# A change to a kernel

A Trainium2 kernel in raw Bass. Each change is traced through the code before it is run; then its result is given, and at the end why.

## The inputs

From the reference program:

~~~python
kernel_name = 'mk_seq_postln_d1_jaxref_r4_702da6'
_drawn_inputs = setup_inputs
def setup_inputs(seed: int=0):
    np.random.seed(seed)
    _w = jnp.asarray
    def _L0_attn_setup():
        import jax, jax.numpy as jnp
        import numpy as np
        B, T, D = (4, 512, 256)
        def ste_sign(x):
            return jax.lax.stop_gradient(jnp.sign(x) - x) + x
        key = jax.random.key(seed)
        kx, kq, kk, kv = jax.random.split(key, 4)
        return {'x': jax.random.normal(kx, (B, T, D), dtype=jnp.float32), 'bv_q': jax.random.normal(kq, (D,), dtype=jnp.float32) * 0.02, 'bv_k': jax.random.normal(kk, (D,), dtype=jnp.float32) * 0.02, 'bv_v': jax.random.normal(kv, (D,), dtype=jnp.float32) * 0.02}
    _L0_attn_in = _L0_attn_setup()
    def _L0_ffn_setup():
        import math
        import jax, jax.numpy as jnp
        import numpy as np
        CAPACITY_FACTOR = 1.25
        key = jax.random.key(seed)
        ks = jax.random.split(key, 5)
        B, S, H, F, E = (4, 1024, 256, 256, 32)
        scale_in = 1.0 / math.sqrt(H)
        scale_mid = 1.0 / math.sqrt(F)
        return {'x': jax.random.normal(ks[0], (B, S, H), dtype=jnp.float32), 'w_router': jax.random.normal(ks[1], (H, E), dtype=jnp.float32) * scale_in, 'w_gate': jax.random.normal(ks[2], (E, H, F), dtype=jnp.float32) * scale_in, 'w_up': jax.random.normal(ks[3], (E, H, F), dtype=jnp.float32) * scale_in, 'w_down': jax.random.normal(ks[4], (E, F, H), dtype=jnp.float32) * scale_mid}
    _L0_ffn_in = _L0_ffn_setup()
    _d = {'L0_attn_x': _L0_attn_in['x'], 'L0_attn_bv_q': _L0_attn_in['bv_q'], 'L0_attn_bv_k': _L0_attn_in['bv_k'], 'L0_attn_bv_v': _L0_attn_in['bv_v'], 'L0_ffn_w_router': _L0_ffn_in['w_router'], 'L0_ffn_w_gate': _L0_ffn_in['w_gate'], 'L0_ffn_w_up': _L0_ffn_in['w_up'], 'L0_ffn_w_down': _L0_ffn_in['w_down']}
    _x0 = _d['L0_attn_x']
    _d['L0_attn_x'] = jax.random.normal(jax.random.fold_in(jax.random.key(seed), 1), (4, 2048, 256), dtype=_x0.dtype)
    del _x0
    return _d
def setup_inputs(seed=0):
    import zlib
    import numpy as np
    out = dict(_drawn_inputs(seed))
    spreads = {}
    factors = {}
    for name, (base, spread) in spreads.items():
        noise = np.random.default_rng([zlib.crc32(name.encode()), seed]).standard_normal(out[name].shape)
        drawn = base * np.exp(spread * noise) if base else spread * noise
        out[name] = jnp.asarray(drawn.astype(out[name].dtype))
    for name, factor in factors.items():
        out[name] = (out[name] * factor).astype(out[name].dtype)
    return out
~~~

## The kernel

This version passes the check below. Parts that the changes do not touch are left out, as marked.

~~~python
from contextlib import ExitStack
import numpy as np
import concourse.bass as bass
from concourse import mybir
ALU = mybir.AluOpType
ACT = mybir.ActivationFunctionType
AX_X = mybir.AxisListType.X
F32 = mybir.dt.float32
F32R = mybir.dt.float32r
BF16 = mybir.dt.bfloat16
U32 = mybir.dt.uint32
P = 128
EPS = 1e-5
MASKED = -30000.0
SKIP = 65536.0
NOBODY = 1 << 20
GT = 4
GQ = GT * P
WRING = 5
SB = 4
PV = SB
SUM = {0: (4, 4), 1: (10, 13), 2: (25, 25), 3: (41, 41)}
STATS = {3: 3, 0: 7, 1: 16, 2: 26}
NORM = {3: (6, 6, 7, 7), 0: (11, 11, 12, 13), 1: (21, 22, 23, 23), 2: (29, 31, 31, 31)}
TURN = {3: 6, 0: 11, 1: 20, 2: 30}
COPY = {3: 8, 0: 16, 1: 27, 2: 33}
ROUTE = {3: 8, 0: 15, 1: 25, 2: 31}
PICK = {3: 9, 0: 19, 1: 27, 2: 34}
COUNT = {3: 9, 0: 18, 1: 27, 2: 34}
EXPS = {3: 12, 0: 20, 1: 29, 2: 38}
PLACE = {3: 12, 0: 23, 1: 31, 2: 38}
GATE = {3: (13, 16), 0: (20, 21), 1: (28, 30), 2: (38, 39)}
AHEAD = (0, 1)
SIGN = {2: 3, 3: 19, 0: 27, 1: 32}
PREP = {2: 3, 3: 16, 0: 25, 1: 34}
QUERY = {2: 6, 3: 19, 0: 30, 1: 39}
KEY = {1: (1, 4), 2: (10, 10), 3: (20, 22), 0: (37, 38)}
VHIGH = {2: 13, 3: 27, 0: 33, 1: 39}
def kernel_body(nc, x, bv_q, bv_k, bv_v, w_router, w_gate, w_up, w_down, out):
    B, T, D = x.shape
    E, _, F = w_gate.shape
    NT = B * T // P
    NG = T // GQ
    DC, FC = D // P, F // P
    N_TOK = B * T
    CAP = -(-5 * N_TOK // (4 * E))
    ROW = D + 2
    CT = -(-CAP // P)
    CFULL = CAP // P
    CREST = CAP - CFULL * P
    SLOTS = E * CAP
    ZR = 2
    assert NG == 4 and DC == 2 and FC == 2 and NT == 64 and CREST > 0 and E == 32
    STEPS = [(g, j) for g in range(NG) for j in range(GT * g + GT)]
    OFF = [0, 4, 12, 24]
    NS = len(STEPS)
    END = [OFF[g] + GT * g + GT for g in range(NG)]
    U = 4
    assert (E - 4) % U == 0
    out_rows = out.rearrange("b t d -> (b t) d")
    buf = nc.dram_tensor("expert_rows", [SLOTS, ROW], F32)
    buf_rows = buf.ap()
    with ExitStack() as ctx:
        def sb(name, shape, dt):
            return ctx.enter_context(nc.sbuf_tensor(name, shape, dt))
        def sem(name):
            return ctx.enter_context(nc.semaphore(name))
        ps = ctx.enter_context(nc.psum_tensor("ps", [P, 8, 512], F32))
        ident = sb("ident", [P, P], F32)
        identb = sb("identb", [P, P], BF16)
        tri = sb("tri", [P, P], BF16)
        onesb = sb("onesb", [P, P], BF16)
        maskb = sb("maskb", [P, P], BF16)
        iota_d = sb("iota_d", [P, GT, E], F32)
# ... lines 75 to 87 left out
        k_t = sb("k_t", [P, DC, T], BF16)
        a_buf = sb("a_buf", [P, 3 * FC * CAP], F32)
        hl_ring = sb("hl_ring", [P, 2, WRING, GQ], F32R)
        res_even = sb("res", [P, GT, D], F32)
        stats = sb("stats", [P, 2, GT, 6], F32)
        mv = sb("mv", [P, GT, 2], F32)
        small = sb("small", [P, 8, GT], F32)
        xrow = sb("xrow", [P, 2, GT, ROW], F32)
        alone = sb("alone", [P, 2, GT, D], F32)
        x1_t = sb("x1_t", [P, DC, GQ], F32)
        top = sb("top", [P, GT], F32)
        cand = sb("cand", [P, GT, E], F32)
        topd = sb("topd", [P, GT], F32)
        hot = sb("hot", [P, GT, E], BF16)
        below = sb("below", [P, GT, E], F32)
        sg = sb("sg", [P, 2, GT, E], F32)
        quot = sb("quot", [P, GT, E], F32)
        pm = sb("pm", [P, GT, E], F32)
        hots = sb("hots", [P, E], F32)
        seen = sb("seen", [P, E], BF16)
        rt = sb("rt", [P, 6, GT], F32)
        slot = sb("slot", [P, 2, GT], U32)
        raw = xall[:, 0:6 * U, :].rearrange("p (s k) f -> p s k f", k=6)
        w_h, w_l = (v_hl[:, n, 0:4 * 2, :].rearrange("p (s k) f -> p s k f", s=2) for n in range(2))
        r_flat = hl_ring[:, :, :, :].rearrange("p a r t -> p (a r t)")
        XN = DC * CAP
        x_h, x_l = (r_flat[:, n * 2 * XN:(n + 1) * 2 * XN].rearrange("p (s k t) -> p s k t", s=2, t=CAP)
                    for n in range(2))
        HN = FC * CAP
        act_s = a_buf[:, 0:HN].rearrange("p (k t) -> p k t", k=FC)
        act_h = a_buf[:, HN:3 * HN].rearrange("p (s k t) -> p s k t", s=2, t=CAP)
        xs = sb("xs", [P, U, CT, ROW], F32)
        zero = xs[:, 0, :, :].rearrange("p a w -> p (a w)")[:, 0:ZR * ROW]
        RO = CT * ROW
# ... lines 122 to 160 left out
        route_step = sem("route_step")
        hot_ready = sem("hot_ready")
        below_ready = sem("below_ready")
        sg_ready = sem("sg_ready")
        counts_done = sem("counts_done")
        pos_read = sem("pos_read")
        seen_ready = sem("seen_ready")
        gate_step = sem("gate_step")
        gate_ready = sem("gate_ready")
        slot_ready = sem("slot_ready")
# ... lines 171 to 194 left out
        os_out = [sem(f"os_out{i}") for i in range(2)]
        def atleast(eng, s, value, settle=False):
            if isinstance(value, int) and value <= 0:
                return
            if settle and not isinstance(value, int):
                value = eng.to_reg(value)
                eng.wait_ge(consts, 10)
            eng.wait_ge(s, value)
        block = ctx.enter_context(nc.Block())
        M0, M1 = 6, 7
        RN = 8
        def cols(k):
            g, j = STEPS[k]
            return g, j, max(0, j - GT * g) * P
        @block.sync
        def _(sp):
            def load_x(b, q):
                src = x[b, q * GQ:(q + 1) * GQ, :].rearrange("(i p) d -> p i d", p=P)
                sp.dma_start(xall[:, bass.ds(b * (T // P) + GT * q, GT), :], src).then_inc(x_in[q], 16)
# ... lines 214 to 225 left out
            def store_alone(G, par):
                atleast(sp, alone_ready, G + 1)
                dst = out_rows[bass.ds(G * GQ, GQ), :].rearrange("(i p) d -> p i d", p=P)
                sp.dma_start(dst, alone[:, par, :, :]).then_inc(alone_out[par], 16)
# ... lines 230 to 235 left out
            def load_raw(e, s):
                for n, w in enumerate((w_gate, w_up, w_down)):
                    sp.dma_start(raw[:, s, 2 * n:2 * n + 2, :],
                                 w[e].rearrange("(c p) f -> p c f", p=P)).then_inc(raw_in[s], 16)
            def load_xs(e, s):
                rows = buf_rows[bass.ds(e * CAP, CAP), :]
                sp.dma_start(xs[:, s, 0:CFULL, :],
                             rows[0:CFULL * P, :].rearrange("(i p) w -> p i w", p=P)).then_inc(xs_in[s], 16)
                sp.dma_start(xs[0:CREST, s, CFULL, :], rows[CFULL * P:CAP, :]).then_inc(xs_in[s], 16)
            last = (B - 1) * NG
            for s in range(U):
# ... lines 247 to 267 left out
        def _(pool):
# ... lines 269 to 274 left out
            g_.memset(identb[:, :], 0.0).then_inc(consts_step, 1)
            g_.memset(tri[:, :], 1.0).then_inc(consts_step, 1)
            g_.memset(maskb[:, :], 0.0).then_inc(consts_step, 1)
            g_.memset(onesb[:, :], 1.0).then_inc(consts, 1)
            g_.memset(mhalf[:, :], -0.5).then_inc(consts, 1)
            g_.memset(mone[:, :], -1.0).then_inc(consts, 1)
# ... lines 281 to 293 left out
            def values_signed(b, q):
                atleast(pool, x_in[q], (b + 1) * 16, settle=True)
                atleast(pool, v_ready, b * NG + q, settle=True)
                g_.tensor_tensor(v_f32, xall[:, bass.ds(b * (T // P) + GT * q, GT), :],
                                 bv_row[:, :].unsqueeze(1).broadcast_to([P, GT, D]), ALU.mult).then_inc(vs_ready, 1)
            def values_low(b, q):
                sl = slice(GT * q, GT * q + GT)
                atleast(pool, vh_ready, b * NG + q + 1, settle=True)
                g_.tensor_tensor(v_hl[:, 1, sl, :], v_f32, v_hl[:, 0, sl, :].bitcast(F32), ALU.subtract)\
                    .then_inc(v_ready, 1)
            def rstd(G, par):
# ... lines 305 to 308 left out
                var = mv[:, :, 1]
                g_.tensor_scalar(small[:, 0, :], var, EPS, None, ALU.add).then_inc(rstd_step, 1)
                g_.tensor_tensor(small[:, 6, :], mv[:, :, 0], mone[:, :], ALU.mult).then_inc(rstd_step, 1)
                atleast(pool, rstd_step, base + 2, settle=True)
                g_.tensor_tensor(small[:, 1, :], small[:, 0, :], mhalf[:, :], ALU.pow).then_inc(rstd_step, 1)
                atleast(pool, rstd_step, base + 3, settle=True)
                g_.tensor_tensor(small[:, 7, :], small[:, 6, :], small[:, 1, :], ALU.mult).then_inc(rstd_step, 1)
                g_.tensor_tensor(small[:, 2, :], var, small[:, 1, :], ALU.mult).then_inc(rstd_step, 1)
                atleast(pool, rstd_step, base + 5, settle=True)
                g_.tensor_tensor(small[:, 3, :], small[:, 2, :], small[:, 1, :], ALU.mult).then_inc(rstd_step, 1)
                atleast(pool, rstd_step, base + 6, settle=True)
                g_.tensor_scalar(small[:, 4, :], small[:, 3, :], EPS / 4, None, ALU.add).then_inc(rstd_step, 1)
                atleast(pool, rstd_step, base + 7, settle=True)
                g_.tensor_tensor(small[:, 5, :], small[:, 4, :], mhalf[:, :], ALU.pow).then_inc(rstd_step, 1)
            def rows_alone(G, half, par):
                atleast(pool, rstd_step, G * RN + RN, settle=True)
                atleast(pool, x1_ready, (G + 1) * GT, settle=True)
                atleast(pool, alone_out[par], half * 16, settle=True)
                g_.tensor_tensor(alone[:, par, :, :], xrow[:, par, :, 0:D],
                                 small[:, 5, :].unsqueeze(2).broadcast_to([P, GT, D]), ALU.mult)\
                    .then_inc(alone_ready, 1)
                g_.tensor_copy(xrow[:, par, :, D + 1].bitcast(U32), tok[:, :]).then_inc(tok_step, 1)
                atleast(pool, tok_step, G * 2 + 1, settle=True)
                g_.tensor_scalar(tok[:, :], tok[:, :], float(GQ), None, ALU.add).then_inc(tok_step, 1)
                atleast(pool, tok_step, G * 2 + 2, settle=True)
            def scatter(G, par):
                atleast(pool, gate_ready, G + 1, settle=True)
                atleast(pool, slot_ready, G + 1, settle=True)
                for i in range(GT):
                    g_.indirect_dma_start(
                        out=buf_rows, out_offset=bass.IndirectOffsetOnAxis(ap=slot[:, par, i:i + 1], axis=0),
                        in_=xrow[:, par, i, :], in_offset=None, bounds_check=SLOTS - 1,
                        oob_is_err=False).then_inc(scattered[par], 16)
            def batch(b, first, last):
                n = b * NG
                if not first:
                    rstd(n - 1, 1)
                    rows_alone(n - 1, 2 * b - 1, 1)
                rstd(n, 0)
                values_signed(b, 2)
                values_low(b, 2)
                rows_alone(n, 2 * b, 0)
                if not first:
                    scatter(n - 1, 1)
                rstd(n + 1, 1)
                values_signed(b, 3)
                if first:
                    pool.wait_ge(zero_out, 16 * (SLOTS // (P * ZR)))
                rows_alone(n + 1, 2 * b, 1)
                scatter(n, 0)
                rstd(n + 2, 0)
                values_low(b, 3)
                if not last:
                    values_signed(b + 1, 0)
                rows_alone(n + 2, 2 * b + 1, 0)
                scatter(n + 1, 1)
                if not last:
                    values_low(b + 1, 0)
                    values_signed(b + 1, 1)
                scatter(n + 2, 0)
                if not last:
                    values_low(b + 1, 1)
# ... lines 371 to 380 left out
            last = (B - 1) * NG
            def numbers(R, n):
                e, p = R * U + n, n % 2
                atleast(pool, xs_in[n % U], 32 * (R + n // U + 1), settle=True)
                if n // 2 > 1 or not isinstance(R, int) or R > 0:
                    atleast(pool, os_out[p], 16 * CT * (R * (U // 2) + n // 2 - 1), settle=True)
                for t, rows in ((slice(0, CFULL), P), (slice(CFULL, CT), CREST)):
                    g_.tensor_copy(ids[0:rows, n % U, t], xs[0:rows, n % U, t, D + 1].bitcast(U32))\
                        .then_inc(ids_half, 1)
                atleast(pool, ids_half, 2 * e + 2, settle=True)
                pool.sem_inc(ids_ready, 1)
            def second_rstd(R, n):
                e, p = R * U + n, n % 2
                atleast(pool, zmv_ready, (e + 1) * CT, settle=True)
                g_.tensor_scalar(zrs[:, p, 0, :], zmv[:, p, :, 1], EPS / 4, None, ALU.add).then_inc(zr_step, 1)
                g_.tensor_tensor(zrs[:, p, 3, :], zmv[:, p, :, 0], mone[:, 0:CT], ALU.mult).then_inc(zr_step, 1)
                atleast(pool, zr_step, 3 * e + 2, settle=True)
                g_.tensor_tensor(zrs[:, p, 1, :], zrs[:, p, 0, :], mhalf[:, 0:CT], ALU.pow)\
                    .then_inc(zr_step, 1)
                atleast(pool, zr_step, 3 * e + 3, settle=True)
                g_.tensor_tensor(zrs[:, p, 2, :], zrs[:, p, 3, :], zrs[:, p, 1, :], ALU.mult)\
                    .then_inc(zrs_ready, 1)
            def store(R, n, tiles=range(CT)):
                e, p = R * U + n, n % 2
                atleast(pool, ids_ready, e + 1, settle=True)
                for t in tiles:
                    atleast(pool, os_ready, e * CT + t + 1, settle=True)
                    rows = P if t < CFULL else CREST
                    g_.indirect_dma_start(
                        out=out_rows, out_offset=bass.IndirectOffsetOnAxis(ap=ids[0:rows, n % U, t:t + 1], axis=0),
                        in_=o_s[0:rows, p, t, :], in_offset=None, bounds_check=N_TOK - 1,
                        oob_is_err=False).then_inc(os_out[p], 16)
            rstd(last + 3, 1)
            rows_alone(last + 3, 2 * B - 1, 1)
# ... lines 415 to 417 left out
            def turn(R, n):
                if n >= 3:
                    store(R, n - 3, range(1))
                if n >= 2:
                    second_rstd(R, n - 2)
                numbers(R, n)
                if n >= 3:
                    store(R, n - 3, range(1, CT))
# ... lines 426 to 431 left out
            RL = (E - 4) // U
# ... lines 433 to 443 left out
        def _(act):
            s_ = nc.scalar
            act.wait_ge(consts, 10)
            s_.activation(spare[:, :], spare[:, :], ACT.Sigmoid).then_inc(table_ready, 1)
            act.wait_ge(small_in, 64)
            s_.activation(bsgn[:, :, :], bvec[:, :, :], ACT.Sign).then_inc(bsgn_ready, 1)
            s_.activation(bv_row[:, :], bv_row[:, :], ACT.Sign).then_inc(bsgn_ready, 1)
            act.wait_ge(bsgn_ready, 2)
            def signs(b, q):
                act.wait_ge(x_in[q], (b + 1) * 16)
                atleast(act, sgn_turned, b * NG + q)
                s_.activation(sgn[:, :, :], xall[:, bass.ds(b * (T // P) + GT * q, GT), :], ACT.Sign)\
                    .then_inc(sgn_ready, 1)
            def values_high(b, q):
                act.wait_ge(vs_ready, b * NG + q + 1)
                atleast(act, pv_done, (b - 1) * NS + OFF[3] + GT * q + GT)
                s_.activation(v_hl[:, 0, GT * q:GT * q + GT, :], v_f32, ACT.Copy).then_inc(vh_ready, 1)
            def keys(b, q, c):
                n = b * NG + q
                act.wait_ge(qt_ready, n + 1)
                s_.activation(k_t[:, c, q * GQ:(q + 1) * GQ], q_t[:, c, q * GQ:(q + 1) * GQ], ACT.Copy,
                              scale=qk_sgn[:, c:c + 1]).then_inc(kt_ready, 1)
            def weights(b, k):
                g, j, lo = cols(k)
                n = b * NS + k
                act.wait_ge(scores_ready, n + 1)
                atleast(act, pv_done, n - WRING + 1)
                s_.activation(hl_ring[:, 0, k % WRING, lo:GQ], ps[:, k % SB, lo:GQ], ACT.Sigmoid, scale=0.25)\
                    .then_inc(ah_ready, 1)
                s_.activation(ps[:, k % SB, lo:GQ], ps[:, k % SB, lo:GQ], ACT.Sigmoid, scale=0.25)\
                    .then_inc(a_ready, 1)
            def normalise(G, turn, par, tiles=range(GT)):
                act.wait_ge(rstd_step, G * RN + 4)
                atleast(act, scattered[par], turn * 16 * GT)
                for i in tiles:
                    s_.activation(xrow[:, par, i, 0:D], res[par][:, i, :], ACT.Identity,
                                  bias=small[:, 7, i:i + 1], scale=small[:, 1, i:i + 1]).then_inc(x1_ready, 1)
            def copy_x1t(G):
                act.wait_ge(x1_turned, G + 1)
                atleast(act, logits_done, G)
                for c in range(DC):
                    s_.activation(x1_t[:, c, :], ps[:, M0 + c, :], ACT.Copy).then_inc(x1t_ready, 1)
            def gates(G):
                act.wait_ge(below_ready, G + 1)
                atleast(act, gate_ready, G)
                s_.activation(sg[:, 0, :, :], below[:, :, :], ACT.Sigmoid).then_inc(sg_ready, 1)
                s_.activation(sg[:, 1, :, :], below[:, :, :], ACT.Sigmoid, scale=-1.0).then_inc(sg_ready, 1)
            def high_weights(R, n):
                e, s, p = R * U + n, n % U, n % 2
                act.wait_ge(raw_in[s], 48 * (R + n // U + 1))
                atleast(act, gu_done, FC * (e - 1))
                atleast(act, wl_ready, e - 1)
                s_.activation(w_h[:, p, :, :], raw[:, s, 0:4, :], ACT.Copy).then_inc(wh_ready, 1)
            def batch(b, first, last):
                for k in range(NS):
                    weights(b, k)
                    for g in (3, 0, 1, 2):
                        if g == 3 and first:
                            continue
                        bb = b - 1 if g == 3 else b
                        turn = 2 * b + {3: -1, 0: 0, 1: 0, 2: 1}[g]
                        for i in range(GT):
                            if k == NORM[g][i]:
                                normalise(bb * NG + g, turn, g % 2, range(i, i + 1))
                        if k == COPY[g]:
                            copy_x1t(bb * NG + g)
                        if k == EXPS[g]:
                            gates(bb * NG + g)
                    if first and k == 3:
                        values_high(0, 1)
                    for q in range(NG):
                        for c in range(DC):
                            if k == KEY[q][c] and not (q == 0 and last):
                                keys(b + 1 if q == 0 else b, q, c)
                        if q in AHEAD and last:
                            continue
                        bb = b + 1 if q in AHEAD else b
                        if k == SIGN[q]:
                            signs(bb, q)
                        if k == VHIGH[q]:
                            values_high(bb, q)
                    if last and k in (NS - 4, NS - 2):
                        act.wait_ge(pv_done, (B - 1) * NS + OFF[3] + 2 * GT)
                        high_weights(0, (k - NS + 4) // 2)
# ... lines 528 to 540 left out
            act.wait_ge(table_ready, 1)
            s_.activation(spare[:, :], spare[:, :], ACT.Silu).then_inc(table_ready, 1)
            def high_x(R, n):
                e, p = R * U + n, n % 2
                act.wait_ge(xs_turned, e + 1)
                atleast(act, gu_done, FC * (e - 1))
                atleast(act, xl_ready, e - 1)
                s_.activation(x_h[:, p, :, :], ps[:, 0:DC, 0:CAP], ACT.Copy).then_inc(xh_ready, 1)
            def silu(R, n, f):
                e = R * U + n
                act.wait_ge(gu_done, FC * e + f + 1)
                atleast(act, h_ready, FC * (e - 1) + f + 1)
                s_.activation(act_s[:, f, :], ps[:, 2 + 2 * f, 0:CAP], ACT.Silu).then_inc(silu_ready, 1)
            def second_norm(R, n):
                e, p = R * U + n, n % 2
                act.wait_ge(zrs_ready, e + 1)
                atleast(act, os_out[p], 16 * CT * (R * (U // 2) + n // 2))
                for t in range(CT):
                    rows = P if t < CFULL else CREST
                    s_.activation(o_s[0:rows, p, t, :], z[0:rows, p, t, :], ACT.Identity,
                                  bias=zrs[0:rows, p, 2, t:t + 1], scale=zrs[0:rows, p, 1, t:t + 1])\
                        .then_inc(os_ready, 1)
            def turn(R, n, ahead=True):
                if ahead and n >= 1:
                    high_weights(R, n + 1)
                silu(R, n, 0)
                if ahead:
                    high_x(R, n + 1)
                if n >= 2:
                    second_norm(R, n - 2)
                silu(R, n, 1)
# ... lines 572 to 579 left out
            RL = (E - 4) // U
# ... lines 581 to 585 left out
        def _(pe):
            mm = nc.tensor.matmul
            def keep_warm(n, bank=0, moving=q_t[:, 0, 0:GQ]):
                for _ in range(n):
                    mm(ps[:, bank, 0:moving.shape[-1]], onesb[:, :], moving, start=True, stop=True)
# ... lines 591 to 624 left out
            def turn_signs(b, q):
                n = b * NG + q
                pe.wait_ge(sgn_ready, n + 1)
                o = ps[:, M1, :].bitcast(BF16).rearrange("p (c t) -> p c t", c=DC)
                for c in range(DC):
                    for i in range(GT):
                        last = nc.tensor.transpose(o[:, c, i * P:(i + 1) * P], sgn[:, i, c * P:(c + 1) * P],
                                                   identb[:, :])
                last.then_inc(sgn_turned, 1)
            def turn_x1(G, par):
                for i in range(GT):
                    pe.wait_ge(x1_ready, G * GT + i + 1)
                    for c in range(DC):
                        last = nc.tensor.transpose(ps[:, M0 + c, i * P:(i + 1) * P],
                                                   xrow[:, par, i, c * P:(c + 1) * P], ident[:, :])
                last.then_inc(x1_turned, 1)
            def router(G):
                pe.wait_ge(x1t_ready, DC * (G + 1))
                for i in range(GT):
                    for c in range(DC):
                        last = mm(ps[:, M0, i * E:(i + 1) * E], x1_t[:, c, i * P:(i + 1) * P], w_r[:, c, :],
                                  start=(c == 0), stop=(c == DC - 1))
                last.then_inc(logits_done, 1)
            def counts(G):
                pe.wait_ge(hot_ready, G + 1)
                pe.wait_ge(seen_ready, G + 1)
                for i in range(GT):
                    o = ps[:, M0, i * E:(i + 1) * E]
                    mm(o, tri[:, :], hot[:, i, :], start=True, stop=False)
                    for h in range(i):
                        mm(o, onesb[:, :], hot[:, h, :], start=False, stop=False)
                    last = mm(o, onesb[:, :], seen[:, :], start=False, stop=True)
                last.then_inc(counts_done, 1)
            def batch(b, first, last):
                for k in range(NS):
                    if k + SB < NS:
                        scores(b, k + SB)
                    elif not last:
                        scores(b + 1, k + SB - NS)
                    values(b, k)
                    for g in (3, 0, 1, 2):
                        if g == 3 and first:
                            continue
                        G = (b - 1 if g == 3 else b) * NG + g
                        if k == TURN[g]:
                            prepared = b * NG + 2 + sum(PREP[q] < k for q in (2, 3, 0, 1))
                            if last:
                                prepared = min(prepared, B * NG)
                            atleast(pe, pos_read, G)
                            pe.wait_ge(qt_ready, prepared)
                            turn_x1(G, g % 2)
                        if k == ROUTE[g]:
                            router(G)
                        if k == COUNT[g]:
                            counts(G)
                    for q in range(NG):
                        if k == PREP[q] and not (q in AHEAD and last):
                            bb = b + 1 if q in AHEAD else b
                            atleast(pe, qt_ready, bb * NG + q)
                            turn_signs(bb, q)
# ... lines 685 to 691 left out
            for k in range(SB):
                scores(0, k)
            keep_warm(2, bank=M0)
            batch(0, True, False)
            for b in range(1, B - 1):
                batch(b, False, False)
            batch(B - 1, False, True)
            G = B * NG - 1
            pe.wait_ge(al_ready, B * NS)
            keep_warm(14)
            pe.wait_ge(pos_read, G)
            turn_x1(G, 1)
            router(G)
            keep_warm(6)
            counts(G)
            keep_warm(44)
            def turn_x(R, n):
                e, s = R * U + n, n % U
                pe.wait_ge(xs_in[s], 32 * (R + n // U + 1))
                atleast(pe, xh_ready, e)
                atleast(pe, xl_ready, e)
                for c in range(DC):
                    for t in range(CT):
                        m = P if t < CFULL else CREST
                        last = nc.tensor.transpose(ps[:, c, t * P:t * P + m], xs[0:m, s, t, c * P:(c + 1) * P],
                                                   ident[0:m, 0:m])
                last.then_inc(xs_turned, 1)
            def gate_up(R, n, f):
                e, p = R * U + n, n % 2
                if f == 0:
                    pe.wait_ge(wl_ready, e + 1)
                    pe.wait_ge(xh_ready, e + 1)
                    pe.wait_ge(xl_ready, e + 1)
                atleast(pe, h_ready, FC * (e - 1) + f + 1)
                for u in range(2):
                    o = ps[:, 2 + 2 * f + u, 0:CAP]
                    for c in range(DC):
                        wh = w_h[:, p, 2 * u + c, f * P:(f + 1) * P]
                        wl = w_l[:, p, 2 * u + c, f * P:(f + 1) * P]
                        mm(o, wh, x_h[:, p, c, :], start=(c == 0), stop=False)
                        mm(o, wh, x_l[:, p, c, :], start=False, stop=False)
                        last = mm(o, wl, x_h[:, p, c, :], start=False, stop=(c == DC - 1))
                last.then_inc(gu_done, 1)
            def down(R, n):
                e, s, p = R * U + n, n % U, n % 2
                pe.wait_ge(h_ready, FC * (e + 1))
                pe.wait_ge(raw_in[s], 48 * (R + n // U + 1))
                atleast(pe, z_step, e * CT)
                for t in range(CT):
                    m = P if t < CFULL else CREST
                    o = ps[0:m, 6 + t // 2, (t % 2) * D:(t % 2 + 1) * D]
                    for f in range(FC):
                        last = mm(o, act_h[:, p, f, t * P:t * P + m], raw[:, s, 4 + f, :], start=(f == 0),
                                  stop=(f == FC - 1))
                    last.then_inc(y_done, 1)
            def turn(R, n, ahead=True):
                gate_up(R, n, 0)
                if ahead:
                    turn_x(R, n + 1)
                if n >= 1:
                    down(R, n - 1)
                gate_up(R, n, 1)
            pe.wait_ge(below_ready, B * NG)
            pe.wait_ge(pos_read, B * NG)
            turn_x(0, 0)
            keep_warm(8, bank=M0)
            turn(0, 0)
            turn(0, 1)
            with pe.Fori(0, (E - 4) // U) as R:
                for n in range(2, 2 + U):
                    turn(R, n)
            RL = (E - 4) // U
            turn(RL, 2)
            turn(RL, 3, ahead=False)
            down(RL, 3)
        @block.vector
        def _(dve):
            v_ = nc.vector
            dve.wait_ge(bsgn_ready, 1)
            v_.tensor_tensor(qk_sgn[:, :], bsgn[:, 0, :], bsgn[:, 1, :], ALU.mult).then_inc(qksgn_ready, 1)
            v_.memset(seen[:, :], 0.0).then_inc(seen_ready, 1)
            dve.wait_ge(qksgn_ready, 1)
            dve.wait_ge(consts, 10)
            def queries(b, q):
                n = b * NG + q
                dve.wait_ge(sgn_turned, n + 1)
                o = ps[:, M1, :].bitcast(BF16).rearrange("p (c t) -> p c t", c=DC)
                v_.tensor_copy(q_t[:, :, q * GQ:(q + 1) * GQ], o).then_inc(qt_ready, 1)
            def low(b, k):
                g, j, lo = cols(k)
                n = b * NS + k
                r = k % WRING
                dve.wait_ge(ah_ready, n + 1)
                dve.wait_ge(a_ready, n + 1)
                atleast(dve, pv_done, n - WRING + 1)
                v_.tensor_tensor(hl_ring[:, 1, r, lo:GQ], ps[:, k % SB, lo:GQ],
                                 hl_ring[:, 0, r, lo:GQ].bitcast(F32), ALU.subtract).then_inc(al_ready, 1)
            def residual(G, i, done, par):
                dve.wait_ge(pv_done, done)
                atleast(dve, x1_ready, (G - 1) * GT)
                v_.tensor_tensor(res[par][:, i:i + 2, :], ps[:, PV + i // 2, :].rearrange("p (i d) -> p i d", d=D),
                                 xall[:, bass.ds(G * GT + i, 2), :], ALU.add).then_inc(res_ready, 2)
            def row_statistics(G, i, par):
                dve.wait_ge(res_ready, G * GT + i + 2)
                for t in (i, i + 1):
                    v_.bn_stats(stats[:, par, t, :], res[par][:, t, :]).then_inc(stats_step, 1)
            def statistics(G, par):
                row_statistics(G, GT - 2, par)
                dve.wait_ge(stats_step, (G + 1) * GT)
                atleast(dve, rstd_step, G * RN, settle=True)
                for i in range(GT):
                    v_.bn_aggr(mv[:, i, :], stats[:, par, i, :]).then_inc(mv_ready, 1)
            SN = 7
            def pick(G, part):
                base = G * SN
                if part == 0:
                    dve.wait_ge(logits_done, G + 1)
                    logits = ps[:, M0, 0:GT * E].rearrange("p (i e) -> p i e", e=E)
                    v_.tensor_reduce(top[:, :], logits, AX_X, ALU.max).then_inc(route_step, 1)
                    dve.wait_ge(route_step, base + 1)
                    atleast(dve, sg_ready, 2 * G)
                    v_.tensor_tensor(below[:, :, :], logits, top[:, :].unsqueeze(2).broadcast_to([P, GT, E]),
                                     ALU.subtract).then_inc(below_ready, 1)
                    return
                dve.wait_ge(below_ready, G + 1)
                v_.scalar_tensor_tensor(out=cand[:, :, :], in0=below[:, :, :], scalar=0.0, in1=iota_d[:, :, :],
                                        op0=ALU.is_equal, op1=ALU.mult).then_inc(route_step, 1)
                dve.wait_ge(route_step, base + 2)
                v_.tensor_reduce(topd[:, :], cand[:, :, :], AX_X, ALU.max).then_inc(route_step, 1)
                dve.wait_ge(route_step, base + 3)
                v_.tensor_tensor(hot[:, :, :], iota_d[:, :, :],
                                 topd[:, :].unsqueeze(2).broadcast_to([P, GT, E]), ALU.is_equal)\
                    .then_inc(hot_ready, 1)
            def place(G, par):
                base = G * SN + 3
                dve.wait_ge(counts_done, G + 1)
                v_.tensor_tensor(pm[:, :, :], hot[:, :, :],
                                 ps[:, M0, 0:GT * E].rearrange("p (i e) -> p i e", e=E), ALU.mult)\
                    .then_inc(pos_read, 1)
                v_.tensor_reduce(hots[:, :], hot[:, :, :].rearrange("p i e -> p e i"), AX_X, ALU.add)\
                    .then_inc(route_step, 1)
                dve.wait_ge(pos_read, G + 1)
                v_.tensor_reduce(rt[:, 0, :], pm[:, :, :], AX_X, ALU.add).then_inc(route_step, 1)
                dve.wait_ge(route_step, base + 1)
                v_.tensor_tensor(seen[:, :], seen[:, :], hots[:, :], ALU.add).then_inc(seen_ready, 1)
                dve.wait_ge(route_step, base + 2)
                v_.tensor_scalar(rt[:, 1, :], rt[:, 0, :], CAP + 0.5, SKIP, ALU.is_gt, ALU.mult)\
                    .then_inc(route_step, 1)
                v_.scalar_tensor_tensor(out=rt[:, 2, :], in0=topd[:, :], scalar=-float(CAP), in1=rt[:, 0, :],
                                        op0=ALU.mult, op1=ALU.add).then_inc(route_step, 1)
                dve.wait_ge(route_step, base + 4)
                v_.scalar_tensor_tensor(out=slot[:, par, :], in0=rt[:, 2, :], scalar=E * CAP - 1.0, in1=rt[:, 1, :],
                                        op0=ALU.add, op1=ALU.add).then_inc(slot_ready, 1)
            def gate(G, par, part):
                if part == 0:
                    dve.wait_ge(sg_ready, 2 * G + 2)
                    v_.reciprocal(quot[:, :, :], sg[:, 1, :, :]).then_inc(gate_step, 1)
                    dve.wait_ge(gate_step, 3 * G + 1)
                    v_.scalar_tensor_tensor(out=quot[:, :, :], in0=quot[:, :, :], scalar=2.0, in1=sg[:, 0, :, :],
                                            op0=ALU.mult, op1=ALU.mult).then_inc(gate_step, 1)
                    return
                dve.wait_ge(gate_step, 3 * G + 2)
                v_.tensor_reduce(rt[:, 3, :], quot[:, :, :], AX_X, ALU.add).then_inc(gate_step, 1)
                dve.wait_ge(gate_step, 3 * G + 3)
                v_.reciprocal(xrow[:, par, :, D], rt[:, 3, :]).then_inc(gate_ready, 1)
            def low_weights(R, n):
                e, s, p = R * U + n, n % U, n % 2
                dve.wait_ge(wh_ready, e + 1)
                v_.tensor_tensor(w_l[:, p, :, :], raw[:, s, 0:4, :], w_h[:, p, :, :].bitcast(F32),
                                 ALU.subtract).then_inc(wl_ready, 1)
            def add_pair(b, g, i):
                residual(b * NG + g, i, b * NS + END[g] - GT + i + 2, g % 2)
                if i > 0:
                    row_statistics(b * NG + g, i - 2, g % 2)
            def batch(b, first, last):
                for k in range(NS):
                    low(b, k)
                    for g in range(NG):
                        for i in (0, 2):
                            if k == SUM[g][i // 2]:
                                add_pair(b, g, i)
                            if k + NS == SUM[g][i // 2] and not first:
                                add_pair(b - 1, g, i)
                    for g in (3, 0, 1, 2):
                        if g == 3 and first:
                            continue
                        G = (b - 1 if g == 3 else b) * NG + g
                        if k == STATS[g]:
                            statistics(G, g % 2)
                        if k in (PICK[g], PICK[g] + 1):
                            pick(G, k - PICK[g])
                        if k == PLACE[g]:
                            place(G, g % 2)
                        for part in range(2):
                            if k == GATE[g][part]:
                                gate(G, g % 2, part)
                    for q in range(NG):
                        if k == QUERY[q] and not (q in AHEAD and last):
                            queries(b + 1 if q in AHEAD else b, q)
# ... lines 891 to 899 left out
            G = B * NG - 1
# ... lines 901 to 912 left out
            def low_x(R, n):
                e, p = R * U + n, n % 2
                dve.wait_ge(xh_ready, e + 1)
                atleast(dve, gu_done, FC * (e - 1))
                v_.tensor_tensor(x_l[:, p, :, :], ps[:, 0:DC, 0:CAP], x_h[:, p, :, :].bitcast(F32),
                                 ALU.subtract).then_inc(xl_ready, 1)
            def hidden(R, n, f):
                e, p = R * U + n, n % 2
                dve.wait_ge(silu_ready, FC * e + f + 1)
                atleast(dve, y_done, (e - 1) * CT)
                v_.tensor_tensor(act_h[:, p, f, :], act_s[:, f, :], ps[:, 3 + 2 * f, 0:CAP], ALU.mult)\
                    .then_inc(h_ready, 1)
            def z_statistics(e, t, rows, p):
                dve.wait_ge(z_step, e * CT + t + 1)
                v_.bn_stats(zst[0:rows, t, :], z[0:rows, p, t, :]).then_inc(zst_step, 1)
            def combine(R, n):
                e, s, p = R * U + n, n % U, n % 2
                atleast(dve, os_ready, (e - 1) * CT)
                dve.wait_ge(xs_in[s], 32 * (R + n // U + 1))
                for t in range(CT):
                    rows = P if t < CFULL else CREST
                    dve.wait_ge(y_done, e * CT + min(CT, t // 2 * 2 + 2))
                    v_.scalar_tensor_tensor(out=z[0:rows, p, t, :],
                                            in0=ps[0:rows, 6 + t // 2, (t % 2) * D:(t % 2 + 1) * D],
                                            scalar=xs[0:rows, s, t, D:D + 1], in1=xs[0:rows, s, t, 0:D],
                                            op0=ALU.mult, op1=ALU.add).then_inc(z_step, 1)
                    if t > 0:
                        z_statistics(e, t - 1, P, p)
                z_statistics(e, CT - 1, CREST, p)
                atleast(dve, zrs_ready, e - 1, settle=True)
                for t in range(CT):
                    rows = P if t < CFULL else CREST
                    atleast(dve, zst_step, e * CT + t + 1, settle=True)
                    v_.bn_aggr(zmv[0:rows, p, t, :], zst[0:rows, t, :]).then_inc(zmv_ready, 1)
            def turn(R, n, ahead=True):
                hidden(R, n, 0)
                if ahead:
                    low_x(R, n + 1)
                if ahead and n >= 1:
                    low_weights(R, n + 1)
                if n >= 1:
                    combine(R, n - 1)
                hidden(R, n, 1)
# ... lines 956 to 961 left out
            RL = (E - 4) // U
# ... lines 963 to 965 left out
_INS = ["L0_attn_x", "L0_attn_bv_q", "L0_attn_bv_k", "L0_attn_bv_v", "L0_ffn_w_router", "L0_ffn_w_gate",
        "L0_ffn_w_up", "L0_ffn_w_down"]
_OUTS = [((4, 2048, 256), "float32")]
def kernel(**inputs):
# ... lines 970 to 975 left out
    for name in _INS:
        a = _np.ascontiguousarray(inputs[name])
        arrays[f"in_{name}_dram"] = a
        args.append(nc.dram_tensor(f"in_{name}_dram", a.shape, _mybir.dt.from_np(a.dtype), kind="ExternalInput").ap())
    for i, (shape, dtype) in enumerate(_OUTS):
        dt = _mybir.dt.from_np(_np.dtype(dtype))
        args.append(nc.dram_tensor(f"out_{i}_dram", shape, dt, kind="ExternalOutput").ap())
# ... lines 983 to 987 left out
~~~

## The check

Each version is built for the chip and then run in the instruction-level simulator with its race detector on. The run must end, and the outputs must be finite and agree with the reference within bounds. A version can fail by a data race, a semaphore race, a deadlock, NaN or inf, wrong values, a read of memory that it has not written, or a refusal by the build. The simulator fills memory that was never written with NaN and refuses most reads of bytes that still belong to an earlier tile.

## Change 1, to the kernel above

~~~diff
--- before.py
+++ after.py
@@ -96,16 +96,12 @@
         alone = sb("alone", [P, 2, GT, D], F32)
         x1_t = sb("x1_t", [P, DC, GQ], F32)
         top = sb("top", [P, GT], F32)
-        cand = sb("cand", [P, GT, E], F32)
         topd = sb("topd", [P, GT], F32)
-        hot = sb("hot", [P, GT, E], BF16)
-        below = sb("below", [P, GT, E], F32)
-        sg = sb("sg", [P, 2, GT, E], F32)
+        hot = sb("hot", [P, 2, GT + 1, E], BF16)
+        sg_minus = sb("sg_minus", [P, GT, E], F32)
         quot = sb("quot", [P, GT, E], F32)
         pm = sb("pm", [P, GT, E], F32)
-        hots = sb("hots", [P, E], F32)
-        seen = sb("seen", [P, E], BF16)
-        rt = sb("rt", [P, 6, GT], F32)
+        rt = sb("rt", [P, 2, GT], F32)
         slot = sb("slot", [P, 2, GT], U32)
         raw = xall[:, 0:6 * U, :].rearrange("p (s k) f -> p s k f", k=6)
         w_h, w_l = (v_hl[:, n, 0:4 * 2, :].rearrange("p (s k) f -> p s k f", s=2) for n in range(2))
@@ -203,6 +199,11 @@
         block = ctx.enter_context(nc.Block())
         M0, M1 = 6, 7
         RN = 8
+        SN = 6
+        def by_expert(n):
+            return ps[:, M0, n * GT * E:(n + 1) * GT * E].rearrange("p (i e) -> p i e", e=E)
+        logits, pos, cand = by_expert(0), by_expert(1), by_expert(2)
+        own_pos, over = (ps[:, M0, 3 * GT * E + n * GT:3 * GT * E + (n + 1) * GT] for n in range(2))
         def cols(k):
             g, j = STEPS[k]
             return g, j, max(0, j - GT * g) * P
@@ -484,10 +485,10 @@
                 for c in range(DC):
                     s_.activation(x1_t[:, c, :], ps[:, M0 + c, :], ACT.Copy).then_inc(x1t_ready, 1)
             def gates(G):
-                act.wait_ge(below_ready, G + 1)
+                act.wait_ge(route_step, G * SN + 2)
                 atleast(act, gate_ready, G)
-                s_.activation(sg[:, 0, :, :], below[:, :, :], ACT.Sigmoid).then_inc(sg_ready, 1)
-                s_.activation(sg[:, 1, :, :], below[:, :, :], ACT.Sigmoid, scale=-1.0).then_inc(sg_ready, 1)
+                s_.activation(sg_minus[:, :, :], logits, ACT.Sigmoid, scale=-1.0).then_inc(sg_ready, 1)
+                s_.activation(logits, logits, ACT.Sigmoid).then_inc(sg_ready, 1)
             def high_weights(R, n):
                 e, s, p = R * U + n, n % U, n % 2
                 act.wait_ge(raw_in[s], 48 * (R + n // U + 1))
@@ -648,12 +649,13 @@
             def counts(G):
                 pe.wait_ge(hot_ready, G + 1)
                 pe.wait_ge(seen_ready, G + 1)
+                rows = hot[:, G % 2, :, :]
                 for i in range(GT):
-                    o = ps[:, M0, i * E:(i + 1) * E]
-                    mm(o, tri[:, :], hot[:, i, :], start=True, stop=False)
+                    o = pos[:, i, :]
+                    mm(o, tri[:, :], rows[:, i, :], start=True, stop=False)
                     for h in range(i):
-                        mm(o, onesb[:, :], hot[:, h, :], start=False, stop=False)
-                    last = mm(o, onesb[:, :], seen[:, :], start=False, stop=True)
+                        mm(o, onesb[:, :], rows[:, h, :], start=False, stop=False)
+                    last = mm(o, onesb[:, :], rows[:, GT, :], start=False, stop=True)
                 last.then_inc(counts_done, 1)
             def batch(b, first, last):
                 for k in range(NS):
@@ -670,7 +672,8 @@
                             prepared = b * NG + 2 + sum(PREP[q] < k for q in (2, 3, 0, 1))
                             if last:
                                 prepared = min(prepared, B * NG)
-                            atleast(pe, pos_read, G)
+                            atleast(pe, slot_ready, G)
+                            atleast(pe, gate_step, 3 * G - 1)
                             pe.wait_ge(qt_ready, prepared)
                             turn_x1(G, g % 2)
                         if k == ROUTE[g]:
@@ -699,7 +702,8 @@
             G = B * NG - 1
             pe.wait_ge(al_ready, B * NS)
             keep_warm(14)
-            pe.wait_ge(pos_read, G)
+            pe.wait_ge(slot_ready, G)
+            pe.wait_ge(gate_step, 3 * G - 1)
             turn_x1(G, 1)
             router(G)
             keep_warm(6)
@@ -751,8 +755,7 @@
                 if n >= 1:
                     down(R, n - 1)
                 gate_up(R, n, 1)
-            pe.wait_ge(below_ready, B * NG)
-            pe.wait_ge(pos_read, B * NG)
+            pe.wait_ge(slot_ready, B * NG)
             turn_x(0, 0)
             keep_warm(8, bank=M0)
             turn(0, 0)
@@ -769,7 +772,7 @@
             v_ = nc.vector
             dve.wait_ge(bsgn_ready, 1)
             v_.tensor_tensor(qk_sgn[:, :], bsgn[:, 0, :], bsgn[:, 1, :], ALU.mult).then_inc(qksgn_ready, 1)
-            v_.memset(seen[:, :], 0.0).then_inc(seen_ready, 1)
+            v_.memset(hot[:, 0, GT, :], 0.0).then_inc(seen_ready, 1)
             dve.wait_ge(qksgn_ready, 1)
             dve.wait_ge(consts, 10)
             def queries(b, q):
@@ -801,59 +804,52 @@
                 atleast(dve, rstd_step, G * RN, settle=True)
                 for i in range(GT):
                     v_.bn_aggr(mv[:, i, :], stats[:, par, i, :]).then_inc(mv_ready, 1)
-            SN = 7
             def pick(G, part):
                 base = G * SN
                 if part == 0:
                     dve.wait_ge(logits_done, G + 1)
-                    logits = ps[:, M0, 0:GT * E].rearrange("p (i e) -> p i e", e=E)
                     v_.tensor_reduce(top[:, :], logits, AX_X, ALU.max).then_inc(route_step, 1)
                     dve.wait_ge(route_step, base + 1)
-                    atleast(dve, sg_ready, 2 * G)
-                    v_.tensor_tensor(below[:, :, :], logits, top[:, :].unsqueeze(2).broadcast_to([P, GT, E]),
+                    v_.tensor_tensor(logits, logits, top[:, :].unsqueeze(2).broadcast_to([P, GT, E]),
                                      ALU.subtract).then_inc(below_ready, 1)
                     return
                 dve.wait_ge(below_ready, G + 1)
-                v_.scalar_tensor_tensor(out=cand[:, :, :], in0=below[:, :, :], scalar=0.0, in1=iota_d[:, :, :],
+                v_.scalar_tensor_tensor(out=cand, in0=logits, scalar=0.0, in1=iota_d[:, :, :],
                                         op0=ALU.is_equal, op1=ALU.mult).then_inc(route_step, 1)
                 dve.wait_ge(route_step, base + 2)
-                v_.tensor_reduce(topd[:, :], cand[:, :, :], AX_X, ALU.max).then_inc(route_step, 1)
+                v_.tensor_reduce(topd[:, :], cand, AX_X, ALU.max).then_inc(route_step, 1)
                 dve.wait_ge(route_step, base + 3)
-                v_.tensor_tensor(hot[:, :, :], iota_d[:, :, :],
+                v_.tensor_tensor(hot[:, G % 2, 0:GT, :], cand,
                                  topd[:, :].unsqueeze(2).broadcast_to([P, GT, E]), ALU.is_equal)\
                     .then_inc(hot_ready, 1)
             def place(G, par):
                 base = G * SN + 3
                 dve.wait_ge(counts_done, G + 1)
-                v_.tensor_tensor(pm[:, :, :], hot[:, :, :],
-                                 ps[:, M0, 0:GT * E].rearrange("p (i e) -> p i e", e=E), ALU.mult)\
-                    .then_inc(pos_read, 1)
-                v_.tensor_reduce(hots[:, :], hot[:, :, :].rearrange("p i e -> p e i"), AX_X, ALU.add)\
-                    .then_inc(route_step, 1)
+                v_.tensor_tensor(pm[:, :, :], hot[:, G % 2, 0:GT, :], pos, ALU.mult).then_inc(pos_read, 1)
+                with nc.allow_low_precision("whole numbers up to 64 are exact"):
+                    v_.tensor_reduce(hot[:, 1 - G % 2, GT, :], hot[:, G % 2, :, :].rearrange("p i e -> p e i"), AX_X,
+                                     ALU.add).then_inc(seen_ready, 1)
                 dve.wait_ge(pos_read, G + 1)
-                v_.tensor_reduce(rt[:, 0, :], pm[:, :, :], AX_X, ALU.add).then_inc(route_step, 1)
+                v_.tensor_reduce(own_pos, pm[:, :, :], AX_X, ALU.add).then_inc(route_step, 1)
                 dve.wait_ge(route_step, base + 1)
-                v_.tensor_tensor(seen[:, :], seen[:, :], hots[:, :], ALU.add).then_inc(seen_ready, 1)
-                dve.wait_ge(route_step, base + 2)
-                v_.tensor_scalar(rt[:, 1, :], rt[:, 0, :], CAP + 0.5, SKIP, ALU.is_gt, ALU.mult)\
-                    .then_inc(route_step, 1)
-                v_.scalar_tensor_tensor(out=rt[:, 2, :], in0=topd[:, :], scalar=-float(CAP), in1=rt[:, 0, :],
+                v_.tensor_scalar(over, own_pos, CAP + 0.5, SKIP, ALU.is_gt, ALU.mult).then_inc(route_step, 1)
+                v_.scalar_tensor_tensor(out=rt[:, 0, :], in0=topd[:, :], scalar=-float(CAP), in1=own_pos,
                                         op0=ALU.mult, op1=ALU.add).then_inc(route_step, 1)
-                dve.wait_ge(route_step, base + 4)
-                v_.scalar_tensor_tensor(out=slot[:, par, :], in0=rt[:, 2, :], scalar=E * CAP - 1.0, in1=rt[:, 1, :],
+                dve.wait_ge(route_step, base + 3)
+                v_.scalar_tensor_tensor(out=slot[:, par, :], in0=rt[:, 0, :], scalar=E * CAP - 1.0, in1=over,
                                         op0=ALU.add, op1=ALU.add).then_inc(slot_ready, 1)
             def gate(G, par, part):
                 if part == 0:
                     dve.wait_ge(sg_ready, 2 * G + 2)
-                    v_.reciprocal(quot[:, :, :], sg[:, 1, :, :]).then_inc(gate_step, 1)
+                    v_.reciprocal(quot[:, :, :], sg_minus[:, :, :]).then_inc(gate_step, 1)
                     dve.wait_ge(gate_step, 3 * G + 1)
-                    v_.scalar_tensor_tensor(out=quot[:, :, :], in0=quot[:, :, :], scalar=2.0, in1=sg[:, 0, :, :],
+                    v_.scalar_tensor_tensor(out=quot[:, :, :], in0=quot[:, :, :], scalar=2.0, in1=logits,
                                             op0=ALU.mult, op1=ALU.mult).then_inc(gate_step, 1)
                     return
                 dve.wait_ge(gate_step, 3 * G + 2)
-                v_.tensor_reduce(rt[:, 3, :], quot[:, :, :], AX_X, ALU.add).then_inc(gate_step, 1)
+                v_.tensor_reduce(rt[:, 1, :], quot[:, :, :], AX_X, ALU.add).then_inc(gate_step, 1)
                 dve.wait_ge(gate_step, 3 * G + 3)
-                v_.reciprocal(xrow[:, par, :, D], rt[:, 3, :]).then_inc(gate_ready, 1)
+                v_.reciprocal(xrow[:, par, :, D], rt[:, 1, :]).then_inc(gate_ready, 1)
             def low_weights(R, n):
                 e, s, p = R * U + n, n % U, n % 2
                 dve.wait_ge(wh_ready, e + 1)
~~~

### Trace

1. The hunks in order.
   - Tiles: `cand`, `below`, `sg`, `hots` and `seen` go. `hot` becomes `[P,2,GT+1,E]`, `sg_minus` is new, `rt` shrinks to `[P,2,GT]`.
   - Views on PSUM bank M0 = 6: `logits` is columns 0–127, `pos` 128–255, `cand` 256–383, `own_pos` 384–387 and `over` 388–391. `SN` goes from 7 to 6.
   - `gates`: waits on `route_step`, reads and rewrites `logits` in bank 6.
   - `counts`: writes `pos`, reads `hot[:, G%2]`, whose row GT holds the running count.
   - `turn_x1` guards, in the batch and in the tail: `pos_read` becomes `slot_ready` plus `gate_step`.
   - Expert entry: waits on `slot_ready` only.
   - Vector: the memset, `pick`, `place` and `gate` move to the new views.

2. Counting `route_step`. `pick` adds three (top, cand, topd) and `place` adds three (own_pos, over, rt), which makes 6 = `SN`. For G=0, `place` has base 3: it waits for 4 before reading `own_pos` and for 6 before `slot`. For G=5 the range is 30 to 36. All increments come from VectorE and each wait needs every earlier one, so the counts agree. `gates` waits for `G*SN+2`, which is the completion of the `cand` instruction.

3. Does the running count survive the move? The memset clears `hot[:,0,GT,:]`. `place(0)` sums rows 0..4 of half 0 into row GT of half 1, `place(1)` writes back into half 0. `counts(G)` waits `seen_ready >= G+1`, the memset plus G places, so row GT of its half exists. `place(G)` writes the other half, last read on PE by `counts(G-1)`, which finished before `counts_done` reached G+1. `pick(G)` overwrites rows 0..3 last read at G-2. Totals reach at most 64, exact in BF16, and the reduction stands inside `nc.allow_low_precision`.

4. Is `hot` the same one-hot now that `cand` is compared with `topd`? `cand` is the iota value at a maximum and 0 elsewhere; `topd` is its largest. The slot formula `-CAP*topd + pos + E*CAP - 1` implies a descending positive iota (its fill is left out), so zero never equals `topd`. Values are kept.

5. Operand legality. `cand`, `quot`, `pm`, `rt` and `slot` each take one PSUM tensor at most, the other input lying in SBUF. Writes to PSUM are F32. GpSimd touches none of the new views. `over` is written by VectorE before `slot` reads it, through the wait at base+3.

6. Could the stronger PE guard deadlock? `TURN[0]` is k=11 and needs `gate_step >= 3G-1`, the second instruction of `gate(G-1,·,0)`, at VectorE k=13.
   - PE has issued scores up to k=15 and values up to 11 by then.
   - `low(13)` needs `pv_done` of 9 values in the batch. `SUM[1][1]` at k=13 needs 12, which values 0..11 supply.
   - ScalarE reaches `EXPS[3]` = 12 with scores present.
   - `TURN[1]` = 20 needs `PLACE[0]` = 23, with scores issued up to 24, as the former `pos_read` also did.
   No cycle shows.

7. Bytes reused in bank 6. The next `turn_x1` overwrites columns 0–511. `slot_ready >= G` covers the readers of `pos`, `own_pos` and `over`; `gate_step >= 3G-1` covers the last read of `logits`. In steady batches that closes the byte hazard. `sg_minus` is guarded by `gate_ready >= G`.

8. Expert entry. `keep_warm(8, bank=M0)` overwrites all 512 columns, and PE has waited for `slot_ready >= B*NG`, with no `gate_step`. Whether the last `gate(G,1,0)` precedes `place` on VectorE lies in the tail lines left out, so this stays undecided. If it follows `place`, `logits` is overwritten under it.

9. Who else is in bank 6 while `gates` runs? The old `gates` read `below` in SBUF. Now both activations read bank 6, and the second writes it. The release is `act.wait_ge(route_step, G * SN + 2)`. The same increment frees VectorE at `dve.wait_ge(route_step, base + 2)`, whose next instruction is `v_.tensor_reduce(topd[:, :], cand, ...)`, a read of bank 6. After it the `hot` instruction reads `cand` in bank 6 again. Nothing orders ScalarE's accesses against either. Columns 0–127 and 256–383 are disjoint, but the Trainium skill's PSUM page says two engines in one bank and quadrant collide even at disjoint columns, reads against reads included.

10. Does the loop's placement keep them apart? For g=3, `pick` part 1 is at VectorE k=10 and `EXPS[3]` at ScalarE k=12. Those are positions on different queues, not an order. PE has issued scores 13 before `counts` at k=9, so ScalarE can finish weights 12 and sit at the `gates` wait while VectorE is still at k=10. Then increment base+2 starts both at once. For g=0, part 1 and `EXPS` fall at the same k=20, so overlap is more likely still.

11. PE meets the same activations. `counts(G)` waits only for `hot_ready` and `seen_ready` and then writes `pos` in bank 6. Neither `counts` waits for `sg_ready` nor `gates` for `counts_done`, so a matmul write can meet the ScalarE read or write of `logits`. `place(G)` for g=3 at k=12 also reads `pos` and writes `own_pos` with no wait on `sg_ready`, which comes only at `gate`, k=13.

12. Did the earlier code keep the bank serial? `below` left PSUM before `hot_ready`, `counts` followed `hot_ready`, and `place` followed `counts_done`. `combine` even waits for `min(CT, t // 2 * 2 + 2)`, both tiles of a bank, before reading. The change breaks that discipline for bank 6.

13. Weighing. Counts, values, operand rules and steady-state byte hazards hold. The first fault met is the unordered bank sharing between `gates` and the `topd` reduction, then `counts`, in the first group; the expert entry is a lesser unknown. The forecast is a PSUM bank conflict, with the doubt that a checker looking only at overlapping bytes would let it through.

Verdict before the run: it fails with a data race (chance of passing: 33 in 100).

### Result

The version failed with a data race.

~~~text
PsumBankConflict: PSUM bank conflict (core 0): Activation READ(ps) and the earlier DVE READ(ps) both use PSUM bank 6, partitions 0-31, and nothing orders them: the earlier instruction is DVE instruction #52 and engine Activation is only synchronized with DVE instructions through #51.
Prior Instruction I-6773 : DVE TensorReduce wait:S[route_step]>=2 out=[dt.float32@topd_set:[[4, 128], [1, 4]]] in=[dt.float32@ps_set+3328:[[4096, 128], [32, 4], [1, 32]]] op=AluOpType.max axis=AxisListType.X  update:S[route_step]++1
Current Instruction I-1521 : ACT Activation wait:S[route_step]>=2 out=[dt.float32@sg_minus_set:[[128, 128], [1, 128]]] in=[dt.float32@ps_set+3072:[[4096, 128], [1, 128]], 0, -1, 0] func=ActivationFunctionType.Sigmoid  update:S[sg_ready]++1
~~~

## Trying a fix

Step 9 found it: both sides wait for `route_step` >= 2, and DVE #52, the `topd` reduction, meets the Activation read of `logits` in bank 6. Step 11 found the same gap at `counts`. `gates` needs `hot_ready`, and `counts` needs `sg_ready`.

~~~diff
--- before.py
+++ after.py
@@ -486,5 +486,5 @@
                     s_.activation(x1_t[:, c, :], ps[:, M0 + c, :], ACT.Copy).then_inc(x1t_ready, 1)
             def gates(G):
-                act.wait_ge(route_step, G * SN + 2)
+                act.wait_ge(hot_ready, G + 1)
                 atleast(act, gate_ready, G)
                 s_.activation(sg_minus[:, :, :], logits, ACT.Sigmoid, scale=-1.0).then_inc(sg_ready, 1)
@@ -650,4 +650,5 @@
                 pe.wait_ge(hot_ready, G + 1)
                 pe.wait_ge(seen_ready, G + 1)
+                pe.wait_ge(sg_ready, 2 * G + 2)
                 rows = hot[:, G % 2, :, :]
                 for i in range(GT):
@@ -757,4 +758,5 @@
                 gate_up(R, n, 1)
             pe.wait_ge(slot_ready, B * NG)
+            pe.wait_ge(gate_step, 3 * B * NG - 1)
             turn_x(0, 0)
             keep_warm(8, bank=M0)
@@ -842,4 +844,5 @@
                 if part == 0:
                     dve.wait_ge(sg_ready, 2 * G + 2)
+                    dve.wait_ge(counts_done, G + 1)
                     v_.reciprocal(quot[:, :, :], sg_minus[:, :, :]).then_inc(gate_step, 1)
                     dve.wait_ge(gate_step, 3 * G + 1)
~~~

Bank 6 now passes from `pick` to `gates`, `counts`, then `place` and `gate`; the new `counts_done` wait covers groups 0 and 1, where `gate` precedes `place`. Deadlock is the risk: `counts` at k=34 waits for `gates` at 38, yet scores 38 and values 34 are already issued. The other groups leave more room. Expert entry also waits for the last `logits` read. The tails left out are likely compatible, so passing is favoured. Chance of passing: 83 in 100.

The patched version passed the check.

The run confirms the one changed wait and the three added waits together; no hunk was tested alone, and the patched version was not run on a chip. The patch cures the fault and keeps the PSUM views. It gives up the overlap of `gates` with the end of `pick` and with `counts`. The `counts_done` wait answers a hazard that no run reported, and the expert-entry wait a possible one that no run showed. The compatibility of the tails was a guess at left-out lines.

## Why change 1 failed

The deciding rule, from the Trainium skill's PSUM page and enforced by the message, is that two engines may not be in one PSUM bank and quadrant at once, disjoint columns and read against read included.

In the kernel before the change `gates` read `below`, an SBUF tile, so ScalarE was not in bank 6 at that point.

A chip would be harmed if the accesses overlap in time: the page says that colliding readers mostly get wrong data.

The trace in hindsight. Step 9 decided it, naming the shared wait, the bank and the exact pair that the message prints. Step 10's remark that for g=0 part 1 and `EXPS` share k=20 fits the reported group, G=0.

The result settles step 13's doubt: between two engines in PSUM the checker works by bank and 32-partition quadrant, not by overlapping bytes. Step 11's meeting of `counts` with `gates` was not reported, since the run stopped earlier; in the patched version the `sg_ready` wait orders it. Step 11 did not go on to `gate`, whose read of `logits` comes before `place` in groups 0 and 1 and so could meet the matmul writes of `counts`; the `counts_done` wait orders that pair.

Step 8's open question about the expert entry is closed by the `gate_step` wait, whatever the order in the tail; no run shows whether the entry was a fault in the failing version. Step 8 was too quick to say that `logits` is overwritten if the last `gate` follows `place`. `turn_x(0, 0)` comes before `keep_warm(8, bank=M0)` and waits for `xs_in`, the load of the scattered rows, and `scatter` waits for `gate_ready`. If the left-out lines make that load wait for the scatters, PE already came after the last read of `logits`. Step 4 inferred the iota fill from the slot formula, and step 6 leaned on `scores` and `values`, whose definitions are left out.

To carry over. When a change moves an intermediate from SBUF into a PSUM bank that another engine also uses, list every access to that bank by engine and check that each cross-engine pair that shares a 32-partition quadrant of it is ordered, directly or through a chain of waits, even for disjoint columns and for two reads.
